# Per-query sum-of-squares matmuls widened to a full 128-column stationary operand, with a padded squares buffer

A Trainium2 kernel in raw Bass, reviewed for correctness before it was run.

## The reference

~~~python
import numpy as np
import jax
import jax.numpy as jnp
def _softmax(x, axis=-1):
    return jax.nn.softmax(x, axis=axis)
def _gelu(x):
    return jax.nn.gelu(x, approximate=True)
def _silu(x):
    return jax.nn.silu(x)
def _sigmoid(x):
    return jax.nn.sigmoid(x)
def _layernorm(x, axis=-1, eps=1e-05):
    m = jnp.mean(x, axis=axis, keepdims=True)
    v = jnp.var(x, axis=axis, keepdims=True)
    return (x - m) / jnp.sqrt(v + eps)
def _scatter_add(tgt, idx, src, axis=0):
    return tgt.at[idx].add(src)
def _segment_sum(src, seg, n):
    return jax.ops.segment_sum(src, seg, n)
kernel_name = 'mk_flamingo_gated_d1_seqx_r4_8085e8'
def setup_inputs(seed: int=0):
    np.random.seed(seed)
    _w = jnp.asarray
    def _rec_inputs():
        import jax
        import jax.numpy as jnp
        _rk = jax.random.key(seed)
        x = -0.0003929 + 0.9999 * jax.random.normal(jax.random.fold_in(_rk, 1), (32, 100, 512), jnp.float32)
        _lenS = 100 - jax.random.randint(jax.random.fold_in(_rk, 7), (32,), 0, max(1, 100 // 4) + 1, jnp.int32)
        _lenS2 = 361 - jax.random.randint(jax.random.fold_in(_rk, 8), (32,), 0, max(1, 361 // 4) + 1, jnp.int32)
        _ctx_1024P = jax.random.normal(jax.random.fold_in(_rk, 11), (32, 16, 256), jnp.float32)
        _ctx_1024c = jax.random.dirichlet(jax.random.fold_in(_rk, 511), 0.3 * jnp.ones((16,), jnp.float32), (32, 361))
        _ctx_1024t = jnp.einsum('bsk,bkd->bsd', _ctx_1024c, _ctx_1024P)
        _ctx_1024t = _ctx_1024t * jax.lax.rsqrt(jnp.mean(jnp.square(_ctx_1024t)) + 1e-12) * 0.953939
        ctx_1024 = 0.000227908 + 0.99994 * (_ctx_1024t + 0.3 * jax.random.normal(jax.random.fold_in(_rk, 611), (32, 361, 256), jnp.float32))
        _g = jax.random.normal(jax.random.fold_in(_rk, 9001), (2, 1), jnp.float32)
        _g = jnp.sign(_g) * jnp.maximum(jnp.abs(_g), 1.0) + (_g == 0) * 1.0
        g_xattn = _g[0]
        g_ffn = _g[1]
        return (x, ctx_1024, g_xattn, g_ffn)
    x, ctx_1024, g_xattn, g_ffn = _rec_inputs()
    def _L0_xattn_setup():
        import jax, jax.numpy as jnp
        import numpy as np
        EPS = 1e-05
        def rmsnorm(x, g, eps=EPS):
            var = jnp.mean(jnp.square(x), axis=-1, keepdims=True)
            return x * jax.lax.rsqrt(var + eps) * g
        key = jax.random.key(seed)
        ks = jax.random.split(key, 8)
        B, Sq, Skv = (2, 1024, 128)
        dim, cdim, H, D = (512, 256, 16, 128)
        inner = H * D
        s = lambda f: 1.0 / np.sqrt(f)
        return {'hidden_states': jax.random.normal(ks[0], (B, Sq, dim), jnp.float32), 'encoder_hidden_states': jax.random.normal(ks[1], (B, Skv, cdim), jnp.float32), 'Wq': jax.random.normal(ks[2], (dim, inner), jnp.float32) * s(dim), 'Wk': jax.random.normal(ks[3], (cdim, inner), jnp.float32) * s(cdim), 'Wv': jax.random.normal(ks[4], (cdim, inner), jnp.float32) * s(cdim), 'Wo': jax.random.normal(ks[5], (inner, dim), jnp.float32) * s(inner), 'gq': jnp.ones((D,), jnp.float32), 'gk': jnp.ones((D,), jnp.float32)}
    _L0_xattn_all = _L0_xattn_setup()
    _L0_xattn_in = {k: v for k, v in _L0_xattn_all.items() if k in ('Wq', 'Wk', 'Wv', 'Wo', 'gq', 'gk')}
    del _L0_xattn_all
    def _L0_ffn_setup():
        import jax, jax.numpy as jnp
        import numpy as np
        EPS = 1e-05
        def _weight_quant(w):
            scale = jnp.clip(jnp.mean(jnp.abs(w)), EPS, None)
            wq = jnp.clip(jnp.round(w / scale), -1.0, 1.0) * scale
            return w + jax.lax.stop_gradient(wq - w)
        def _act_quant(x):
            scale = 127.0 / jnp.clip(jnp.max(jnp.abs(x), axis=-1, keepdims=True), EPS, None)
            xq = jnp.clip(jnp.round(x * scale), -128.0, 127.0) / scale
            return x + jax.lax.stop_gradient(xq - x)
        def _bitlinear(x, w):
            return jnp.einsum('...i,oi->...o', _act_quant(x), _weight_quant(w))
        key = jax.random.key(seed)
        k1, k2, k3, k4 = jax.random.split(key, 4)
        d_model, d_ffn = (512, 2048)
        B, S = (4, 512)
        x = jax.random.normal(k1, (B, S, d_model), dtype=jnp.float32)
        w_gate = jax.random.normal(k2, (d_ffn, d_model), dtype=jnp.float32) * d_model ** (-0.5)
        w_up = jax.random.normal(k3, (d_ffn, d_model), dtype=jnp.float32) * d_model ** (-0.5)
        w_down = jax.random.normal(k4, (d_model, d_ffn), dtype=jnp.float32) * d_ffn ** (-0.5)
        return {'x': x, 'w_gate': w_gate, 'w_up': w_up, 'w_down': w_down}
    _L0_ffn_all = _L0_ffn_setup()
    _L0_ffn_in = {k: v for k, v in _L0_ffn_all.items() if k in ('w_gate', 'w_up', 'w_down')}
    del _L0_ffn_all
    return {'x': x, 'ctx_1024': ctx_1024, 'g_xattn': g_xattn, 'g_ffn': g_ffn, 'L0_xattn_Wq': _L0_xattn_in['Wq'], 'L0_xattn_Wk': _L0_xattn_in['Wk'], 'L0_xattn_Wv': _L0_xattn_in['Wv'], 'L0_xattn_Wo': _L0_xattn_in['Wo'], 'L0_xattn_gq': _L0_xattn_in['gq'], 'L0_xattn_gk': _L0_xattn_in['gk'], 'L0_ffn_w_gate': _L0_ffn_in['w_gate'], 'L0_ffn_w_up': _L0_ffn_in['w_up'], 'L0_ffn_w_down': _L0_ffn_in['w_down']}
def reference(x, ctx_1024, g_xattn, g_ffn, L0_xattn_Wq, L0_xattn_Wk, L0_xattn_Wv, L0_xattn_Wo, L0_xattn_gq, L0_xattn_gk, L0_ffn_w_gate, L0_ffn_w_up, L0_ffn_w_down):
    import jax
    import jax.numpy as jnp
    def _L0_xattn_ref(hidden_states, encoder_hidden_states, Wq, Wk, Wv, Wo, gq, gk):
        import jax, jax.numpy as jnp
        import numpy as np
        EPS = 1e-05
        def rmsnorm(x, g, eps=EPS):
            var = jnp.mean(jnp.square(x), axis=-1, keepdims=True)
            return x * jax.lax.rsqrt(var + eps) * g
        B, Sq, _ = hidden_states.shape
        Skv = encoder_hidden_states.shape[1]
        D = gq.shape[0]
        H = Wq.shape[1] // D
        scale = 1.0 / np.sqrt(D)
        q = (hidden_states @ Wq).reshape(B, Sq, H, D)
        k = (encoder_hidden_states @ Wk).reshape(B, Skv, H, D)
        v = (encoder_hidden_states @ Wv).reshape(B, Skv, H, D)
        q = rmsnorm(q, gq)
        k = rmsnorm(k, gk)
        scores = jnp.einsum('bqhd,bkhd->bhqk', q, k) * scale
        attn = jax.nn.softmax(scores, axis=-1)
        out = jnp.einsum('bhqk,bkhd->bqhd', attn, v)
        out = out.reshape(B, Sq, H * D)
        return out @ Wo
    def _L0_ffn_ref(x, w_gate, w_up, w_down):
        import jax, jax.numpy as jnp
        import numpy as np
        EPS = 1e-05
        def _weight_quant(w):
            scale = jnp.clip(jnp.mean(jnp.abs(w)), EPS, None)
            wq = jnp.clip(jnp.round(w / scale), -1.0, 1.0) * scale
            return w + jax.lax.stop_gradient(wq - w)
        def _act_quant(x):
            scale = 127.0 / jnp.clip(jnp.max(jnp.abs(x), axis=-1, keepdims=True), EPS, None)
            xq = jnp.clip(jnp.round(x * scale), -128.0, 127.0) / scale
            return x + jax.lax.stop_gradient(xq - x)
        def _bitlinear(x, w):
            return jnp.einsum('...i,oi->...o', _act_quant(x), _weight_quant(w))
        gate = _bitlinear(x, w_gate)
        up = _bitlinear(x, w_up)
        return _bitlinear(jax.nn.silu(gate) * up, w_down)
    x = x + jnp.tanh(g_xattn[0]) * _L0_xattn_ref(_layernorm(x, axis=-1), ctx_1024, L0_xattn_Wq, L0_xattn_Wk, L0_xattn_Wv, L0_xattn_Wo, L0_xattn_gq, L0_xattn_gk)
    x = x + jnp.tanh(g_ffn[0]) * _L0_ffn_ref(_layernorm(x, axis=-1), L0_ffn_w_gate, L0_ffn_w_up, L0_ffn_w_down)
    return x
_drawn_inputs = setup_inputs
def setup_inputs(seed=0):
    import zlib
    import numpy as np
    out = dict(_drawn_inputs(seed))
    spreads = {'L0_xattn_gq': (1.0, 0.2), 'L0_xattn_gk': (1.0, 0.569)}
    factors = {}
    for name, (base, spread) in spreads.items():
        noise = np.random.default_rng([zlib.crc32(name.encode()), seed]).standard_normal(out[name].shape)
        drawn = base * np.exp(spread * noise) if base else spread * noise
        out[name] = jnp.asarray(drawn.astype(out[name].dtype))
    for name, factor in factors.items():
        out[name] = (out[name] * factor).astype(out[name].dtype)
    return out
~~~

## The kernel before

This version passed the check below.

Parts that the change does not touch are left out, as marked.

~~~python
import concourse.bass as bass
from concourse import mybir
from contextlib import ExitStack
F32 = mybir.dt.float32
BF16 = mybir.dt.bfloat16
ALU = mybir.AluOpType
ACT = mybir.ActivationFunctionType
AX_X = mybir.AxisListType.X
EPS = 1e-5
ROUND = 1.5 * 2.0 ** 23
QMAX = 127.0
def started(value):
    return not isinstance(value, int) or value > 0
def product(pe, out, w_hi, w_lo, m_hi, m_lo, first, last):
    pe.matmul(out, w_hi, m_hi, start=first, stop=False)
    pe.matmul(out, w_hi, m_lo, start=False, stop=False)
    return pe.matmul(out, w_lo, m_hi, start=False, stop=last)
def attention_block(nc, x, ctx, g_xattn, wq, wk, wv, wo, gq, gk, x1, wk_split, wq_split, w_scale, w_ffn, w_tern):
    B, SQ, DM = x.shape
    _, SK, DC = ctx.shape
    D = gq.shape[0]
    INNER = wq.shape[1]
    H = INNER // D
    P = 128
    PAIRS = B // 2
    QT = 2 * SQ
    G = 4
    NG = H // G
    UNITS = 2 * NG
    CM = DM // P
    CC = DC // P
    KVT = -(-SK // P)
    KV = [min(P, SK - t * P) for t in range(KVT)]
    SKP = SK + SK % 2
    SKF = KVT * P
    SQR = -(-SQ // 16) * 16
    NT = DM // P
    TWO = 2
    QD = G // TWO
    YB = NT // TWO
    PIECE = INNER // 2
    MATRICES, W_COLS = w_ffn.shape[0] // P, w_ffn.shape[1]
    CHUNKS = 16
    CHUNK = W_COLS // CHUNKS
    SUM_PAIR, TERN_PAIR = 1, 8
    assert (TERN_PAIR - SUM_PAIR - 1) * UNITS >= MATRICES * CHUNKS <= (PAIRS - 1 - TERN_PAIR) * UNITS
    ctx_rows = ctx.rearrange("b s d -> (b s) d")
    x_rows = x.rearrange("b s d -> (b s) d")
    def shared_uses(first, last):
        order = []
        if first:
            order += [("x", 0), ("x", 1)]
            for u in (UNITS - 3, UNITS - 1):
                order += [("q", u, k) for k in range(QD)] + [("qss", u)]
            order += [("m", UNITS, 0), ("m", UNITS, 1)]
        for u in [] if first else range(1, UNITS, 2):
            v = u + 1
            if more_queries(u, last):
                order += [("q", u, 0)]
            if more_queries(u, last):
                order += [("q", u, 1)]
# ... lines 62 to 80 left out
    AT_FIRST = {k: n for n, k in enumerate(shared_uses(True, False))}
    AT_LOOP = {k: n for n, k in enumerate(shared_uses(False, False))}
    AT_LAST = {k: n for n, k in enumerate(shared_uses(False, True))}
    USES = len(AT_LOOP)
# ... lines 85 to 107 left out
    with ExitStack() as stack:
        def sb(name, shape, dt):
            return stack.enter_context(nc.sbuf_tensor(name, shape, dt))
        def sem(name):
            return stack.enter_context(nc.semaphore(name))
        wk_hi, wk_lo = wk_split[:, 0, :, :], wk_split[:, 1, :, :]
        wq_hi, wq_lo = wq_split[:, 0, :, :], wq_split[:, 1, :, :]
        wv_hi, wv_lo = sb("wv_hi", [P, CC, INNER], BF16), sb("wv_lo", [P, CC, INNER], BF16)
        wo_hi, wo_lo = sb("wo_hi", [P, H, DM], BF16), sb("wo_lo", [P, H, DM], BF16)
        early = sb("early", [P, 3 * PIECE], F32)
        prob = early[0:SQ, 0:2 * G * SK].rearrange("p (b h s) -> p b h s", b=2, h=G)
        pT = sb("pT", [P, 2, QD, 2, TWO, KVT, SQR], BF16)
        uT = sb("uT", [P, 2, CC, G, QT], BF16)
        uT_hi, uT_lo = uT[:, 0, :, :, :], uT[:, 1, :, :, :]
        lent_p = pT[:, :, :, :, :, :, :].rearrange("p b k a h t q -> p (b k a h t q)").bitcast(F32)
        lent_u = uT[:, :, :, :, :].rearrange("p a c h q -> p (a c h q)").bitcast(F32)
        slots = [early[:, k * PIECE:(k + 1) * PIECE] for k in range(3)]
        slots += [lent_p[:, k * PIECE:(k + 1) * PIECE] for k in range(2)] + [lent_u[:, 0:PIECE]]
        STAGES = len(slots)
        khat, ksq = sb("khat", [P, 2, G * D], F32), sb("ksq", [P, 2, G * D], F32)
        ctx_early = khat[:, :, :].rearrange("p a n -> p (a n)")[:, 0:KVT * DC].rearrange("p (t d) -> p t d", t=KVT)
        ksplit = sb("ksplit", [P, KVT, 2, G * D], BF16)
        kT = sb("kT", [P, 2, 2, G, SKF], BF16)
        ctx_raw = sb("ctx_raw", [P, KVT, DC], F32)
        nat = sb("nat", [P, 2, 2, KVT, 2, DC], BF16)
        ctxT = sb("ctxT", [P, 2, 2, CC, SKF], BF16)
        xin = sb("xin", [SQ, 2, DM], F32)
        xT_hi, xT_lo = sb("xT_hi", [P, CM, QT], BF16), sb("xT_lo", [P, CM, QT], BF16)
        qT_hi, qT_lo = sb("qT_hi", [P, 2, G, QT], BF16), sb("qT_lo", [P, 2, G, QT], BF16)
        qsq, qsq_split = sb("qsq", [P, TWO, QT], F32), sb("qsq_split", [P, 2, G, QT], BF16)
        qsq_hi, qsq_lo = qsq_split[:, 0, :, :], qsq_split[:, 1, :, :]
        psplit = sb("psplit", [SQR, QD, 2, TWO, SKF], BF16)
        oT_hi, oT_lo = sb("oT_hi", [P, G, QT], BF16), sb("oT_lo", [P, G, QT], BF16)
        assert NT == G
        yT = qsq_split[:, :, :, :].rearrange("p a h q -> p (a h q)").bitcast(F32).rearrange("p (m q) -> p m q", m=NT)
        xres = sb("xres", [SQ, 2, DM], F32)
        w_raw, w_out = sb("w_raw", [P, CHUNK], F32), sb("w_out", [P, CHUNK], BF16)
        w_abs, w_part = sb("w_abs", [P, MATRICES, CHUNKS], F32), sb("w_part", [P, MATRICES], F32)
        w_ones, w_inv = early[:, 2 * G * SK:2 * G * SK + P], sb("w_inv", [P, MATRICES], F32)
        ident, ones = sb("ident", [P, P], F32), sb("ones", [P, 2], BF16)
        minus_half, zeros = sb("minus_half", [P, 2 * G], F32), sb("zeros", [P, P], BF16)
        g_row = sb("g_row", [P, 3], F32)
        gqk, gate = sb("gqk", [P, 1], F32), sb("gate", [P, 1], F32)
        ln_st, ln_mv = sb("ln_st", [SQ, 2, 6], F32), sb("ln_mv", [SQ, 2, 2], F32)
        ln_var, ln_rstd = sb("ln_var", [SQ, 2], F32), sb("ln_rstd", [SQ, 2], F32)
        kss, kvar, krs = (sb(n, [P, 2, G], F32) for n in ("kss", "kvar", "krs"))
        qvar, qrs = sb("qvar", [SQ, 2 * G], F32), sb("qrs", [SQ, 2, 2 * G], F32)
        nmax, nbias = sb("nmax", [SQ, 2, G], F32), sb("nbias", [SQ, 2, G], F32)
        den, rden = sb("den", [SQ, 2, G], F32), sb("rden", [SQ, 2, G], F32)
        def bank(name):
            return stack.enter_context(nc.psum_tensor(name, [P, 512], F32))
        keys_ps = [bank(f"keys_ps{n}") for n in range(2)]
        score_ps = [bank(f"score_ps{n}") for n in range(2)]
        shared_ps = [bank(f"shared_ps{n}") for n in range(2)]
        y_ps = [bank(f"y_ps{n}") for n in range(YB)]
        w_in = [sem(f"w_in{n}") for n in range(STAGES)]
        w_hi_done, w_lo_done = sem("w_hi_done"), sem("w_lo_done")
        consts_ready, ident_zero, small_in = sem("consts_ready"), sem("ident_zero"), sem("small_in")
        gqk_ready, gate_ready = sem("gqk_ready"), sem("gate_ready")
        ctx_in = [sem(f"ctx_in{b}") for b in range(2)]
        x_in = [sem(f"x_in{b}") for b in range(2)]
        xres_in = [sem(f"xres_in{b}") for b in range(2)]
        x1_out = [sem(f"x1_out{b}") for b in range(2)]
        nat_hi_done, nat_ready, nat_zero = sem("nat_hi_done"), sem("nat_ready"), sem("nat_zero")
        ctxT_in = [sem(f"ctxT_in{b}") for b in range(2)]
        ln_st_done, ln_mv_done = sem("ln_st_done"), sem("ln_mv_done")
        ln_var_done, ln_rstd_done, xhat_ready = sem("ln_var_done"), sem("ln_rstd_done"), sem("xhat_ready")
        keys_done, ksq_done, kss_done = sem("keys_done"), sem("ksq_done"), sem("kss_done")
        kvar_done, krs_done, khat_done = sem("kvar_done"), sem("krs_done"), sem("khat_done")
        k_hi_done, k_lo_done = sem("k_hi_done"), sem("k_lo_done")
        kT_in = [sem(f"kT_in{b}") for b in range(2)]
        scored, nmax_done, nbias_done = sem("scored"), sem("nmax_done"), sem("nbias_done")
        exp_done, rden_done = sem("exp_done"), sem("rden_done")
        p_hi_done, p_lo_done = sem("p_hi_done"), sem("p_lo_done")
        pT_in = [sem(f"pT_in{b}") for b in range(2)]
        shared_done, shared_free = sem("shared_done"), sem("shared_free")
        xT_hi_done, u_hi_done = sem("xT_hi_done"), sem("u_hi_done")
        q_hi_done, q_sq_done, o_hi_done = sem("q_hi_done"), sem("q_sq_done"), sem("o_hi_done")
        q_sqhi_done, q_sqlo_done = sem("q_sqhi_done"), sem("q_sqlo_done")
        qrs_done, y_done, y_free, p_zero = sem("qrs_done"), sem("y_done"), sem("y_free"), sem("p_zero")
        y_turned, y_added = sem("y_turned"), sem("y_added")
        w_raw_in, w_summed, w_ones_ready, w_part_done, w_total_done = (
            sem(n) for n in ("w_raw_in", "w_summed", "w_ones_ready", "w_part_done", "w_total_done"))
        w_scale_done, w_inv_done, w_scaled, w_clipped, w_rounded, w_tern_out, w_tern_in = (
            sem(n) for n in ("w_scale_done", "w_inv_done", "w_scaled", "w_clipped", "w_rounded", "w_tern_out", "w_tern_in"))
        pieces = []
        for w, hi, lo, n in ((wk, wk_hi, wk_lo, CC), (wq, wq_hi, wq_lo, CM), (wv, wv_hi, wv_lo, CC)):
            for c in range(n):
                for cols in (slice(a, a + PIECE) for a in range(0, INNER, PIECE)):
                    pieces.append((w[c * P:(c + 1) * P, cols], hi[:, c, cols], lo[:, c, cols]))
            if hi is wk_hi:
                WK_PIECES = len(pieces)
            if hi is wq_hi:
                WQ_PIECES = len(pieces)
        wo_heads = wo.rearrange("(h p) n -> p h n", p=P)
        PER = PIECE // DM
        for h in range(0, H, PER):
            pieces.append((wo_heads[:, h:h + PER, :], wo_hi[:, h:h + PER, :], wo_lo[:, h:h + PER, :]))
        def staged(n, like):
            s = slots[n % STAGES]
            return s if len(like.shape) == 2 else s.rearrange("p (h n) -> p h n", h=PER)
        block = stack.enter_context(nc.Block())
        @block.sync
        def _(sp):
# ... lines 212 to 266 left out
            def chunk_at(n):
                return slice(n // CHUNKS * P, (n // CHUNKS + 1) * P), slice(n % CHUNKS * CHUNK, (n % CHUNKS + 1) * CHUNK)
            def load_chunk(i, u):
                n, m = sum_chunk_of(i, u), tern_chunk_of(i, u)
# ... lines 271 to 285 left out
            def load_ternary(u):
# ... lines 287 to 291 left out
                for m, part, parts in {4: ((0, 0, 4),), 5: ((0, 1, 4),), 6: ((0, 2, 4), (0, 3, 4), (1, 0, 4)),
                                       7: ((1, 1, 4), (1, 2, 4), (1, 3, 4)), 8: ((2, 0, 2), (2, 1, 2))}.get(u, ()):
                    if m == 2 and part == 0:
                        sp.wait_ge(keys_done, tile(PAIRS - 1, UNITS - 1, KVT - 1) + 1)
                    cols = slice(part * (W_COLS // parts), (part + 1) * (W_COLS // parts))
                    dst = gate_up[:, m, cols] if m < 2 else down[:, cols]
                    sp.dma_start(dst, w_tern[m * P:(m + 1) * P, cols]).then_inc(w_tern_in, 16)
# ... lines 299 to 334 left out
        def _(eng):
            pe = nc.tensor
            def shared_bank(i, key):
                n, k = use(i, key)
# ... lines 339 to 341 left out
            def keys(i, u, t):
# ... lines 343 to 346 left out
                if started(n - 1):
                    eng.wait_ge(khat_done, n - 1)
                cols = slice(t * P, t * P + KV[t])
                for c in range(CC):
                    last = product(pe, keys_ps[(u + t) % 2][0:KV[t], :], ctxT[:, b, 0, c, cols], ctxT[:, b, 1, c, cols],
                                   wk_hi[:, c, hg * G * D:(hg + 1) * G * D], wk_lo[:, c, hg * G * D:(hg + 1) * G * D],
                                   c == 0, c == CC - 1)
                last.then_inc(keys_done, 1)
            def scores(i, u, h):
# ... lines 356 to 359 left out
                if started(n - 1):
                    eng.wait_ge(exp_done, n - 1)
                qs = slice(b * SQ, (b + 1) * SQ)
                product(pe, score_ps[h % 2][0:SQ, 0:SK], qT_hi[:, g, h, qs], qT_lo[:, g, h, qs],
                        kT[:, b, 0, h, 0:SK], kT[:, b, 1, h, 0:SK], True, True).then_inc(scored, 1)
            def mixed(i, u, c, par):
                v = u % UNITS
                b, r = v % 2, par if u < UNITS else 1 - par
                ps = shared_bank(i, ("m", u, c))
                if c == 0:
                    eng.wait_ge(nat_ready, ((i + u // UNITS) * 2 + b + 1) * KVT)
                    eng.wait_ge(pT_in[b], probs_turned(i, u))
                for t in range(KVT):
                    cols, rows = slice(c * P, (c + 1) * P), slice(0, KV[t])
                    last = product(pe, ps[:, 0:G * SQ], nat[rows, r, b, t, 0, cols], nat[rows, r, b, t, 1, cols],
                                   pT[rows, b, :, 0, :, t, 0:SQ], pT[rows, b, :, 1, :, t, 0:SQ], t == 0, t == KVT - 1)
                last.then_inc(shared_done, 1)
            def turn_x(i, b):
                ps = shared_bank(i, ("x", b))
                eng.wait_ge(xhat_ready, (i + 1) * 2 + b + 1)
                for c in range(CM):
                    last = pe.transpose(ps[:, c * SQ:(c + 1) * SQ], xin[:, b, c * P:(c + 1) * P], ident[0:SQ, 0:SQ])
                last.then_inc(shared_done, 1)
            def queries(i, u, k):
                hg = (u + 3) // 2
                ps = shared_bank(i, ("q", u, k))
                if hg == NG and k == 0:
                    eng.wait_ge(shared_free, use(i, ("x", 1))[0] + 1)
                for j in range(TWO):
                    h = hg % NG * G + k * TWO + j
                    for c in range(CM):
                        last = product(pe, ps[:, j * QT:(j + 1) * QT], wq_hi[:, c, h * D:(h + 1) * D],
                                       wq_lo[:, c, h * D:(h + 1) * D], xT_hi[:, c, :], xT_lo[:, c, :],
                                       c == 0, c == CM - 1)
                last.then_inc(shared_done, 1)
            def query_squares(i, u):
                ps = shared_bank(i, ("qss", u))
                eng.wait_ge(q_sqlo_done, i * (NG * QD) + ((u + 3) // 2 + 1) * QD)
                for b in range(2):
                    for h in range(G):
                        out, qs = ps[0:SQ, b * G + h:b * G + h + 1], slice(b * SQ, (b + 1) * SQ)
                        pe.matmul(out, qsq_hi[:, h, qs], ones[:, 0:1], start=True, stop=False)
                        last = pe.matmul(out, qsq_lo[:, h, qs], ones[:, 0:1], start=False, stop=True)
                last.then_inc(shared_done, 1)
            def heads_out(i, u, k):
                hg = (u - 2) // 2
                ps = shared_bank(i, ("o", u, k))
                if k == 0:
                    eng.wait_ge(shared_free, use(i, ("m", u - 1, CC - 1))[0] + 1)
                for j in range(TWO):
                    h = k * TWO + j
                    cols = slice((hg * G + h) * D, (hg * G + h + 1) * D)
                    for c in range(CC):
                        last = product(pe, ps[:, j * QT:(j + 1) * QT], wv_hi[:, c, cols], wv_lo[:, c, cols],
                                       uT_hi[:, c, h, :], uT_lo[:, c, h, :], c == 0, c == CC - 1)
                last.then_inc(shared_done, 1)
            def project(i, u, m):
                hg = (u - 2) // 2
                out = y_ps[m // TWO][:, m % TWO * QT:(m % TWO + 1) * QT]
                if hg == 0 and m % TWO == 0:
                    eng.wait_ge(y_added, i * 2 + 1)
                    if i == TERN_PAIR - 1:
                        eng.wait_ge(w_scale_done, 1)
                    pe.matmul(y_ps[m // TWO][:, 0:TWO * QT], zeros[:, :], wk_hi[:, 0, 0:TWO * QT],
                              start=True, stop=False)
                for h in range(G):
                    if m == 0 and h % TWO == 0:
                        eng.wait_ge(shared_free, use(i, ("o", u, h // TWO))[0] + 1)
                    last = product(pe, out, wo_hi[:, hg * G + h, m * P:(m + 1) * P],
                                   wo_lo[:, hg * G + h, m * P:(m + 1) * P], oT_hi[:, h, :], oT_lo[:, h, :],
                                   False, hg == NG - 1 and h == G - 1 and m % TWO == TWO - 1)
                if hg == NG - 1 and m % TWO == TWO - 1:
                    last.then_inc(y_done, 1)
            def turn_y(i, b):
                eng.wait_ge(y_free, (i + 1) * YB)
                for m in range(NT):
                    last = pe.transpose(y_ps[b][0:SQ, m * P:(m + 1) * P], yT[:, m, b * SQ:(b + 1) * SQ], ident[:, :])
                last.then_inc(y_turned, 1)
            def weight_totals(i):
                eng.wait_ge(w_ones_ready, 1)
                eng.wait_ge(w_part_done, 1)
                eng.wait_ge(y_added, i * 2 + 1)
                pe.matmul(y_ps[0][:, 0:MATRICES], w_ones[:, :], w_part[:, :], start=True,
                          stop=True).then_inc(w_total_done, 1)
            def first_turn(i, u):
                keys(i, u + 2, 0), keys(i, u + 2, 1)
# ... lines 446 to 515 left out
        def _(eng):
# ... lines 517 to 551 left out
            def queries_square(i, u, k):
                n, p = use(i, ("q", u, k))
                ps, heads = shared_ps[p][:, 0:TWO * QT].rearrange("p (h q) -> p h q", h=TWO), slice(k * TWO, (k + 1) * TWO)
                eng.wait_ge(shared_done, n + 1)
                if started(i * (NG * QD) + (u + 3) // 2 * QD + k):
                    eng.wait_ge(q_sqlo_done, i * (NG * QD) + (u + 3) // 2 * QD + k)
                act.activation(qsq[:, :, :], ps, ACT.Square).then_inc(q_sq_done, 1)
                act.activation(qsq_hi[:, heads, :], ps, ACT.Square).then_inc(q_sqhi_done, 1)
            def queries_hi(i, u, k):
                n, p = use(i, ("q", u, k))
                g, heads = (u + 3) // 2 % 2, slice(k * TWO, (k + 1) * TWO)
                eng.wait_ge(shared_done, n + 1)
                ps = shared_ps[p][:, 0:TWO * QT].rearrange("p (h q) -> p h q", h=TWO)
                act.activation(qT_hi[:, g, heads, :], ps, ACT.Copy, scale=gqk[:, 0:1]).then_inc(q_hi_done, 1)
            def heads_out_hi(i, u, k):
                n, p = use(i, ("o", u, k))
                eng.wait_ge(shared_done, n + 1)
                copy(oT_hi[:, k * TWO:(k + 1) * TWO, :],
                     shared_ps[p][:, 0:TWO * QT].rearrange("p (h q) -> p h q", h=TWO)).then_inc(o_hi_done, 1)
            def weight_chunk(i, u):
                n, m = sum_chunk_of(i, u), tern_chunk_of(i, u)
# ... lines 573 to 686 left out
        def _(eng):
# ... lines 688 to 704 left out
            def row_max(i, u, h):
                b = u % 2
                eng.wait_ge(scored, head(i, u, h) + 1)
                dve.tensor_reduce(nmax[:, b, h:h + 1], score_ps[h % 2][0:SQ, 0:SK], AX_X, ALU.max,
                                  negate=True).then_inc(nmax_done, 1)
            def row_bias(i, u, h):
                v = u % UNITS
# ... lines 712 to 727 left out
            def mixed_lo(i, u, c):
                n, k = use(i, ("m", u, c))
                eng.wait_ge(u_hi_done, i * (UNITS * CC) + (u * CC + c + 1))
                cols = slice((u % 2) * SQ, (u % 2 + 1) * SQ)
                low(uT_lo[:, c, :, cols], shared_ps[k][:, 0:G * SQ].rearrange("p (h q) -> p h q", h=G),
                    uT_hi[:, c, :, cols]).then_inc(shared_free, 1)
            def turn_x_lo(i, b):
                n, k = use(i, ("x", b))
                eng.wait_ge(xT_hi_done, (i + 1) * 2 + b + 1)
                cols = slice(b * SQ, (b + 1) * SQ)
                low(xT_lo[:, :, cols], shared_ps[k][:, 0:CM * SQ].rearrange("p (c q) -> p c q", c=CM),
                    xT_hi[:, :, cols]).then_inc(shared_free, 1)
# ... lines 740 to 748 left out
            def queries_lo(i, u, k):
                n, p = use(i, ("q", u, k))
                g, heads = (u + 3) // 2 % 2, slice(k * TWO, (k + 1) * TWO)
                eng.wait_ge(q_hi_done, i * (NG * QD) + ((u + 3) // 2 * QD + k + 1))
                dve.scalar_tensor_tensor(out=qT_lo[:, g, heads, :],
                                         in0=shared_ps[p][:, 0:TWO * QT].rearrange("p (h q) -> p h q", h=TWO),
                                         scalar=gqk[:, 0:1], in1=qT_hi[:, g, heads, :], op0=ALU.mult,
                                         op1=ALU.subtract).then_inc(shared_free, 1)
# ... lines 757 to 763 left out
            def heads_out_lo(i, u, k):
                n, p = use(i, ("o", u, k))
                eng.wait_ge(o_hi_done, i * (NG * QD) + ((u - 2) // 2 * QD + k + 1))
                low(oT_lo[:, k * TWO:(k + 1) * TWO, :],
                    shared_ps[p][:, 0:TWO * QT].rearrange("p (h q) -> p h q", h=TWO),
                    oT_hi[:, k * TWO:(k + 1) * TWO, :]).then_inc(shared_free, 1)
            def project_out(i, k):
                eng.wait_ge(y_done, i * YB + k + 1)
                dve.tensor_copy(yT[:, k * TWO:(k + 1) * TWO, :],
                                y_ps[k][:, 0:TWO * QT].rearrange("p (h q) -> p h q", h=TWO)).then_inc(y_free, 1)
            def residual(i, b):
                eng.wait_ge(y_turned, i * 2 + (b + 1))
# ... lines 776 to 915 left out
        def _(eng):
            pool = nc.gpsimd
            def key_scale(i, u, t):
                k, n = (u + t) % 2, tile(i, u, t)
                eng.wait_ge(kss_done, n + 1)
                pool.tensor_scalar(kvar[0:KV[t], k, :], kss[0:KV[t], k, :], 1.0 / D, EPS,
                                   ALU.mult, ALU.add).then_inc(kvar_done, 1)
                eng.wait_ge(kvar_done, n + 1)
                pool.tensor_tensor(krs[0:KV[t], k, :], kvar[0:KV[t], k, :], minus_half[0:KV[t], 0:G],
                                   ALU.pow).then_inc(krs_done, 1)
            def keys_lo(i, u, t):
                eng.wait_ge(k_hi_done, tile(i, u, t) + 1)
                pool.tensor_tensor(ksplit[0:KV[t], t, 1, :], khat[0:KV[t], (u + t) % 2, :], ksplit[0:KV[t], t, 0, :],
                                   ALU.subtract).then_inc(k_lo_done, 1)
            def query_squares_lo(i, u, k):
                heads = slice(k * TWO, (k + 1) * TWO)
                n = i * (NG * QD) + ((u + 3) // 2 * QD + k + 1)
                eng.wait_ge(q_sq_done, n)
                eng.wait_ge(q_sqhi_done, n)
                pool.tensor_tensor(qsq_lo[:, heads, :], qsq[:, :, :], qsq_hi[:, heads, :],
                                   ALU.subtract).then_inc(q_sqlo_done, 1)
            def query_scale(i, u):
                n, k = use(i, ("qss", u))
                eng.wait_ge(shared_free, n + 1)
                pool.tensor_tensor(qrs[:, (u + 3) // 2 % 2, :], qvar[:, :], minus_half[0:SQ, 0:2 * G],
                                   ALU.pow).then_inc(qrs_done, 1)
            def deviation(i, b):
                n = (i + 1) * 2 + b + 1
                eng.wait_ge(ln_mv_done, n)
                pool.tensor_scalar(ln_var[:, b:b + 1], ln_mv[:, b, 1:2], EPS, None,
                                   ALU.add).then_inc(ln_var_done, 1)
                eng.wait_ge(ln_var_done, n)
                pool.tensor_tensor(ln_rstd[:, b:b + 1], ln_var[:, b:b + 1], minus_half[0:SQ, 0:1],
                                   ALU.pow).then_inc(ln_rstd_done, 1)
            def split_ctx(j, b, t, par, raw):
                n = (j * 2 + b) * KVT + t
                if t == 0:
                    eng.wait_ge(ctx_in[b], (j + 1) * 32)
                    if not (isinstance(j, int) and j == 0):
                        eng.wait_ge(shared_done, use(j - 1, ("m", 1, CC - 1))[0] + 1)
                pool.tensor_copy(nat[0:KV[t], par, b, t, 0, :], raw[0:KV[t], t, :]).then_inc(nat_hi_done, 1)
                eng.wait_ge(nat_hi_done, n + 1)
                pool.tensor_tensor(nat[0:KV[t], par, b, t, 1, :], raw[0:KV[t], t, :], nat[0:KV[t], par, b, t, 0, :],
                                   ALU.subtract).then_inc(nat_ready, 1)
            def round_chunk(i, u):
                m = tern_chunk_of(i, u)
                if (i, u) == (SUM_PAIR, 1):
                    eng.wait_ge(w_lo_done, len(pieces))
                    pool.memset(w_ones[:, :], 1.0).then_inc(w_ones_ready, 1)
                if m is not None:
                    eng.wait_ge(w_scaled, m + 1)
                    pool.tensor_scalar(w_raw[:, :], w_raw[:, :], ROUND + 1.0, ROUND - 1.0,
                                       ALU.min, ALU.max).then_inc(w_clipped, 1)
                    if m > 0:
                        eng.wait_ge(w_tern_out, m * 16)
                    eng.wait_ge(w_clipped, m + 1)
                    pool.tensor_scalar(w_out[:, :], w_raw[:, :], -ROUND, 1.0, ALU.add, ALU.mult).then_inc(w_rounded, 1)
            def first_turn(i, u):
                key_scale(i, u + 2, 0), key_scale(i, u + 2, 1), keys_lo(i, u + 2, 0)
                key_scale(i, u + 2, 2), keys_lo(i, u + 2, 1), keys_lo(i, u + 2, 2)
            def two_turns(i, u):
# ... lines 977 to 1001 left out
                if kv:
                    key_scale(i, v + 2, 1), keys_lo(i, v + 2, 0)
                if new_ctx:
                    split_ctx(i + 1, b, 1, 1 - par, ctx_raw)
                if kv:
                    key_scale(i, v + 2, 2)
                if u == 1 and not last:
                    deviation(i, 0)
                if kv:
                    keys_lo(i, v + 2, 1), keys_lo(i, v + 2, 2)
                round_chunk(i, v)
                if new_ctx:
                    split_ctx(i + 1, b, 2, 1 - par, ctx_raw)
            pool.memset(ident[:, :], 0.0).then_inc(ident_zero, 1)
            pool.memset(ones[:, :], 1.0).then_inc(consts_ready, 1)
            pool.memset(minus_half[:, :], -0.5).then_inc(consts_ready, 1)
            pool.memset(ksplit[:, KVT - 1, :, :], 0.0).then_inc(consts_ready, 1)
            pool.memset(nat[:, :, :, KVT - 1, :, :], 0.0).then_inc(nat_zero, 1)
            eng.wait_ge(nat_zero, 1)
            eng.wait_ge(ident_zero, 1)
            pool.affine_select(out=ident[:, :], in_=ident[:, :], compare_op=ALU.not_equal, fill=1.0, base=0,
                               pattern=[[-1, P]], channel_multiplier=1).then_inc(consts_ready, 1)
            pool.memset(zeros[:, :], 0.0).then_inc(p_zero, 1)
            pool.memset(psplit[:, :, :, :, :], 0.0).then_inc(p_zero, 1)
            eng.wait_ge(p_zero, 2)
            eng.wait_ge(consts_ready, 4)
            eng.sem_inc(consts_ready, 2)
            for b, raw in enumerate((ctx_raw, ctx_early)):
                for t in range(KVT):
                    split_ctx(0, b, t, 0, raw)
            deviation(-1, 0), deviation(-1, 1)
            for u in range(UNITS, UNITS + 2):
                key_scale(-1, u, 0), key_scale(-1, u, 1), keys_lo(-1, u, 0)
                key_scale(-1, u, 2), keys_lo(-1, u, 1), keys_lo(-1, u, 2)
            for u in (UNITS - 3, UNITS - 1):
                query_squares_lo(-1, u, 0), query_squares_lo(-1, u, 1)
                query_scale(-1, u)
            first_turn(-1, UNITS)
            for i in range(PAIRS):
                for u in range(1, UNITS, 2):
                    two_turns(i, u)
def ffn_block(nc, x1, g_ffn, wk_split, wq_split, wscale, out):
    TOK, DM = x1.shape
    P = 128
    F = wq_split.shape[3]
    TILES = TOK // P
    CM, FT = DM // P, F // P
    CH = 512
    FC = F // CH
    OB = CH // P
    HB = 2 * OB
    HG = FT // HB
    HALF = HB * P
    assert TOK % P == 0 and TILES % 2 == 1 and TILES > 5 and HG == 2
    TURNS = (TILES - 5) // 2
    with ExitStack() as stack:
        def sb(name, shape, dt):
            return stack.enter_context(nc.sbuf_tensor(name, shape, dt))
        def sem(name):
            return stack.enter_context(nc.semaphore(name))
# ... lines 1062 to 1080 left out
        def bank(name, dt=F32):
            return stack.enter_context(nc.psum_tensor(name, [P, 2048 // mybir.dt.size(dt)], dt))
# ... lines 1083 to 1150 left out
        def _(eng):
            pool = nc.gpsimd
            pool.memset(minus_half[:, :], -0.5).then_inc(consts_ready, 1)
            eng.wait_ge(consts_ready, 1)
            def deviation(t):
                eng.wait_ge(mv_done, t + 1)
                eng.sem_inc(pool_passed, 1)
                pool.tensor_scalar(var[:, :], mv[:, 1:2], EPS, None, ALU.add).then_inc(var_done, 1)
                eng.wait_ge(var_done, t + 1)
                pool.tensor_tensor(rstd[:, :], var[:, :], minus_half[:, :], ALU.pow).then_inc(rstd_done, 1)
            def step(t, s, ahead):
                if ahead >= 4:
# ... lines 1163 to 1167 left out
        def _(eng):
            pe = nc.tensor
            def gate_up(t, s):
                eng.wait_ge(xqT_in[s], (t - s) * 8 + 16)
                for f in range(FC):
                    for w, ps, free, done in ((gT, gate_ps, sil_done, gate_done), (uT, up_ps, hid_done, up_done)):
                        if started(t * FC + (f - 1)):
                            eng.wait_ge(free, t * FC + (f - 1))
                        for c in range(CM):
                            last = pe.matmul(ps[f % 2][:, :], xqT[:, s, c, :], w[:, c, f * CH:(f + 1) * CH],
                                             start=c == 0, stop=c == CM - 1)
                        last.then_inc(done, 1)
            def down(t, s):
                eng.wait_ge(res_done, t + 1)
                for f in range(FT):
                    if f % HB == 0:
                        eng.wait_ge(hT_in[s][f // HB], (t - s) * 8 + 16)
                    last = pe.matmul(down_ps[s][:, :], hT[:, s, f, :], dT[:, f, :], start=f == 0, stop=f == FT - 1)
                last.then_inc(down_done, 1)
            def step(t, s, ahead):
# ... lines 1188 to 1194 left out
        def _(eng):
# ... lines 1196 to 1211 left out
            def quantise(t, s, a):
                cols = slice(a * HALF, (a + 1) * HALF)
                eng.wait_ge(hinv_done, t + 1)
                act.activation(hid[:, s, cols], hid[:, s, cols], ACT.Copy, bias=ROUND,
                               scale=hinv[:, s:s + 1]).then_inc(hq_done, 1)
            def cast_hidden(t, s, a):
                cols = slice(a * HALF, (a + 1) * HALF)
                eng.wait_ge(hq_done, t * 2 + (a + 1))
                if isinstance(t, int) and t >= 2:
# ... lines 1221 to 1257 left out
        def _(eng):
# ... lines 1259 to 1265 left out
            def x_quant(t, s):
# ... lines 1267 to 1270 left out
                dve.tensor_reduce(xmax[:, :], xin[:, s, :], AX_X, ALU.max,
                                  apply_absolute_value=True).then_inc(xmax_done, 1)
                eng.wait_ge(xmax_done, t + 1)
                dve.tensor_scalar(xstep[:, :], xmax[:, :], EPS, 1.0 / QMAX, ALU.max, ALU.mult).then_inc(xstep_done, 1)
# ... lines 1275 to 1281 left out
            def hidden(t, s):
# ... lines 1283 to 1285 left out
                for f in range(FC):
                    cols = slice(f * CH, (f + 1) * CH)
                    eng.wait_ge(up_done, t * FC + (f + 1))
                    eng.wait_ge(sil_done, t * FC + (f + 1))
# ... lines 1290 to 1292 left out
                    dve.tensor_reduce(hmaxs[:, f:f + 1], hid[:, s, cols], AX_X, ALU.max,
                                      apply_absolute_value=True).then_inc(hmaxs_done, 1)
            def hidden_scale(t, s):
                eng.wait_ge(hmaxs_done, (t + 1) * FC)
# ... lines 1297 to 1337 left out
def build(nc, x, ctx, g_xattn, g_ffn, wq, wk, wv, wo, gq, gk, w_ffn, out):
    B, SQ, DM = x.shape
    P, INNER = 128, wq.shape[1]
    x1 = nc.dram_tensor("x1_rows", [B * SQ, DM], F32, kind="Internal").ap()
    w_tern = nc.dram_tensor("w_tern", list(w_ffn.shape), BF16, kind="Internal").ap()
    with ExitStack() as stack:
        wk_split = stack.enter_context(nc.sbuf_tensor("wk_split", [P, 2, wk.shape[0] // P, INNER], BF16))
        wq_split = stack.enter_context(nc.sbuf_tensor("wq_split", [P, 2, wq.shape[0] // P, INNER], BF16))
        w_scale = stack.enter_context(nc.sbuf_tensor("w_scale", [P, w_ffn.shape[0] // P], F32))
        attention_block(nc, x, ctx, g_xattn, wq, wk, wv, wo, gq, gk, x1, wk_split, wq_split, w_scale, w_ffn, w_tern)
        ffn_block(nc, x1, g_ffn, wk_split, wq_split, w_scale, out.rearrange("b s d -> (b s) d"))
_INS = ["x", "ctx_1024", "g_xattn", "g_ffn", "L0_xattn_Wq", "L0_xattn_Wk", "L0_xattn_Wv", "L0_xattn_Wo",
        "L0_xattn_gq", "L0_xattn_gk"]
_FFN = ["L0_ffn_w_gate", "L0_ffn_w_up", "L0_ffn_w_down"]
def kernel(**inputs):
# ... lines 1353 to 1357 left out
    for name in _INS:
        a = np.ascontiguousarray(inputs[name])
        arrays[f"in_{name}"] = a
        args.append(nc.dram_tensor(f"in_{name}", a.shape, mybir.dt.from_np(a.dtype), kind="ExternalInput").ap())
# ... lines 1362 to 1364 left out
    args.append(nc.dram_tensor("in_ffn", w.shape, mybir.dt.from_np(w.dtype), kind="ExternalInput").ap())
    out = nc.dram_tensor("out", inputs["x"].shape, F32, kind="ExternalOutput").ap()
# ... lines 1367 to 1370 left out
~~~

## The change

The per-query sums of squares are computed by using 100-column slices of the squares buffer as the stationary operand against a column of ones. The change widens each slice to 128 columns, so that every load is a full-width bf16 weight load and can take the fast path. The extra 28 output rows are ignored. Each plane of `qsq_split` gets a tail of `PAD` columns, zeroed once at start-up, so that the last slice stays inside its plane. The fp32 view `yT`, which borrows this buffer, is rebuilt over the new layout.

~~~diff
--- before.py
+++ after.py
@@ -33,8 +33,9 @@
     KV = [min(P, SK - t * P) for t in range(KVT)]
     SKP = SK + SK % 2
     SKF = KVT * P
     SQR = -(-SQ // 16) * 16
+    PAD = -(-(P - SQ) // 16) * 16
     NT = DM // P
     TWO = 2
     QD = G // TWO
     YB = NT // TWO
@@ -133,14 +134,15 @@
         ctxT = sb("ctxT", [P, 2, 2, CC, SKF], BF16)
         xin = sb("xin", [SQ, 2, DM], F32)
         xT_hi, xT_lo = sb("xT_hi", [P, CM, QT], BF16), sb("xT_lo", [P, CM, QT], BF16)
         qT_hi, qT_lo = sb("qT_hi", [P, 2, G, QT], BF16), sb("qT_lo", [P, 2, G, QT], BF16)
-        qsq, qsq_split = sb("qsq", [P, TWO, QT], F32), sb("qsq_split", [P, 2, G, QT], BF16)
-        qsq_hi, qsq_lo = qsq_split[:, 0, :, :], qsq_split[:, 1, :, :]
+        qsq, qsq_split = sb("qsq", [P, TWO, QT], F32), sb("qsq_split", [P, 2, G * QT + PAD], BF16)
+        qsq_hi, qsq_lo = (qsq_split[:, a, 0:G * QT].rearrange("p (h q) -> p h q", h=G) for a in range(2))
         psplit = sb("psplit", [SQR, QD, 2, TWO, SKF], BF16)
         oT_hi, oT_lo = sb("oT_hi", [P, G, QT], BF16), sb("oT_lo", [P, G, QT], BF16)
         assert NT == G
-        yT = qsq_split[:, :, :, :].rearrange("p a h q -> p (a h q)").bitcast(F32).rearrange("p (m q) -> p m q", m=NT)
+        yT = qsq_split[:, :, :].rearrange("p a n -> p (a n)").bitcast(F32)[:, 0:NT * QT].rearrange(
+            "p (m q) -> p m q", m=NT)
         xres = sb("xres", [SQ, 2, DM], F32)
         w_raw, w_out = sb("w_raw", [P, CHUNK], F32), sb("w_out", [P, CHUNK], BF16)
         w_abs, w_part = sb("w_abs", [P, MATRICES, CHUNKS], F32), sb("w_part", [P, MATRICES], F32)
         w_ones, w_inv = early[:, 2 * G * SK:2 * G * SK + P], sb("w_inv", [P, MATRICES], F32)
@@ -182,9 +184,9 @@
         pT_in = [sem(f"pT_in{b}") for b in range(2)]
         shared_done, shared_free = sem("shared_done"), sem("shared_free")
         xT_hi_done, u_hi_done = sem("xT_hi_done"), sem("u_hi_done")
         q_hi_done, q_sq_done, o_hi_done = sem("q_hi_done"), sem("q_sq_done"), sem("o_hi_done")
-        q_sqhi_done, q_sqlo_done = sem("q_sqhi_done"), sem("q_sqlo_done")
+        q_sqhi_done, q_sqlo_done, sq_zero = sem("q_sqhi_done"), sem("q_sqlo_done"), sem("sq_zero")
         qrs_done, y_done, y_free, p_zero = sem("qrs_done"), sem("y_done"), sem("y_free"), sem("p_zero")
         y_turned, y_added = sem("y_turned"), sem("y_added")
         w_raw_in, w_summed, w_ones_ready, w_part_done, w_total_done = (
             sem(n) for n in ("w_raw_in", "w_summed", "w_ones_ready", "w_part_done", "w_total_done"))
@@ -396,11 +398,11 @@
                 ps = shared_bank(i, ("qss", u))
                 eng.wait_ge(q_sqlo_done, i * (NG * QD) + ((u + 3) // 2 + 1) * QD)
                 for b in range(2):
                     for h in range(G):
-                        out, qs = ps[0:SQ, b * G + h:b * G + h + 1], slice(b * SQ, (b + 1) * SQ)
-                        pe.matmul(out, qsq_hi[:, h, qs], ones[:, 0:1], start=True, stop=False)
-                        last = pe.matmul(out, qsq_lo[:, h, qs], ones[:, 0:1], start=False, stop=True)
+                        out, qs = ps[:, b * G + h:b * G + h + 1], slice(h * QT + b * SQ, h * QT + b * SQ + P)
+                        pe.matmul(out, qsq_split[:, 0, qs], ones[:, 0:1], start=True, stop=False)
+                        last = pe.matmul(out, qsq_split[:, 1, qs], ones[:, 0:1], start=False, stop=True)
                 last.then_inc(shared_done, 1)
             def heads_out(i, u, k):
                 hg = (u - 2) // 2
                 ps = shared_bank(i, ("o", u, k))
@@ -1022,8 +1024,10 @@
             pool.affine_select(out=ident[:, :], in_=ident[:, :], compare_op=ALU.not_equal, fill=1.0, base=0,
                                pattern=[[-1, P]], channel_multiplier=1).then_inc(consts_ready, 1)
             pool.memset(zeros[:, :], 0.0).then_inc(p_zero, 1)
             pool.memset(psplit[:, :, :, :, :], 0.0).then_inc(p_zero, 1)
+            pool.memset(qsq_split[:, :, G * QT:], 0.0).then_inc(sq_zero, 1)
+            eng.wait_ge(sq_zero, 1)
             eng.wait_ge(p_zero, 2)
             eng.wait_ge(consts_ready, 4)
             eng.sem_inc(consts_ready, 2)
             for b, raw in enumerate((ctx_raw, ctx_early)):
~~~

## The check

The check is the build for the chip, then a run in the instruction-level simulator with its race detector on. The run must end, and the outputs must be finite and agree with the reference within bounds. The ways it can end:

A. it passes
B. a data race: two accesses to the same memory (SBUF, PSUM or DRAM) that nothing orders, a PSUM bank conflict among them
C. a semaphore race: a wait that different increments can meet, or an increment or clear that is not ordered with a wait and can change what the wait sees
D. deadlock or hang: instructions wait on each other for ever, whether the build finds the cycle, the simulator stops, or the run times out
E. NaN or inf turns up in an output or on the way
F. wrong values: finite, but they differ from the reference by more than the check allows
G. a read of memory that was never written or still holds another tile's data, or an access out of bounds
H. the build refuses the kernel: no space, an operand or instruction that the hardware rules do not allow, or a check of the builder such as low-precision accumulation
I. the chip stops the program with an error

## The review, before the run

Sizes: SQ=100, QT=200, G=NT=4, G·QT=800 and PAD=32. `qsq_split` is therefore [128, 2, 832] bf16.

**Bounds.** The widest read is h=3, b=1: `slice(h * QT + b * SQ, h * QT + b * SQ + P)` = 700..828, inside 832. Every other slice runs only into columns of the next batch or head. All of those are written before `eng.wait_ge(q_sqlo_done, ...)` passes, because that wait counts both QD halves.

**First use of the pad.** Pool clears `qsq_split[:, :, G * QT:]` and waits on `sq_zero` before any `query_squares_lo`. PE waits on `q_sqlo_done`, so the memset is ordered before the first read. `sq_zero` has one increment and one wait.

**Alias with `yT` (least trusted).** Before the change, `yT` covered exactly the two planes of 800. It is now the flattened 1664 bf16 elements viewed as 832 fp32, cut to `[:, 0:NT * QT]`. That is bf16 elements 0..1599: plane 0 entire with its pad (800..831), then plane 1 columns 0..767. Plane 1's pad, flat 1632..1663, is untouched.

`project_out(i, 1)` writes `yT[:, 2:4, :]`, fp32 columns 400..799. Columns 400..415 of that range are plane 0's pad. Nothing clears the pad again: the ACT and Pool writes go through `qsq_hi`/`qsq_lo`, which stop at 800, and the memset runs once.

From pair 0's first output onward, the h=3, b=1 hi matmul reads columns 800..827 as bf16, which are 14 fp32 values of y per partition. The upper halves are ordinary numbers. The lower halves are mantissa bits, and about one in 256 has an all-ones bf16 exponent, which is NaN or Inf. With 14·128 = 1792 lower halves per pair, about seven such values are expected each pair. Large random exponents can also overflow the sum.

These values reach only output rows 100..127 of column 7. `query_scale` uses `qvar[SQ, ...]`, and later users of the bank overwrite it with `start=True`. The final output should therefore stay right. A simulator that checks instruction operands or results for finiteness would still stop at this matmul.

**Races on the pad.** `turn_y` waits on `y_free` on PE before later `query_squares`, so the DVE write precedes the PE read. The next `project_out` waits on `y_done`, raised by later PE matmuls, so the old read precedes the new write. Elsewhere `yT` occupies a subset of what it aliased before.

**PSUM.** The output grows from 100 to 128 rows in the same bank, still owned through `shared_bank`. 100 rows already touched all four quadrants, so the region cleared by `start=True` is unchanged. Each column's two-matmul group closes before the next opens.

**SBUF space.** Summing the `sb` calls plus the three tensors in `build` gives about 212,460 bytes per partition. Rounding each tensor to 32 bytes gives about 212,704. The Trainium skill's SBUF page puts the usable space near 208 KiB, or 212,992 bytes. The change adds 128 bytes. It is tight but appears to fit.

**Operands.** The stationary operand is [128,128] bf16 at unit step, the moving operand is `ones[:, 0:1]`, and the output is [128,1] fp32. All are legal. The bitcast follows the pattern used for `lent_u`. The fp32 start stays aligned, and 832 is even.

**Numerics.** Rows 0..99 contract the same data as before, so their values do not change.

**Deadlock.** No new cross-engine wait is added.

The doubt that remains is whether non-finite values in discarded rows are caught. The code zeroes pads that it reads (`nat`, `ksplit`, `psplit`), which suggests that clean contents matter even where results are thrown away.

Chances: A 27%, B 3%, C 1%, D 1%, E 60%, F 2%, G 3%, H 3%, I 0%.

Forecast: E

## The result

The version produced NaN or inf.

~~~text
NonfiniteError: qsq_split has 9 nan elements, 0.054931640625%
~~~

## The repair

A later version passed the same check. Against the failing version:

~~~diff
--- before.py
+++ after.py
@@ -129,25 +129,25 @@
         ctx_early = khat[:, :, :].rearrange("p a n -> p (a n)")[:, 0:KVT * DC].rearrange("p (t d) -> p t d", t=KVT)
         ksplit = sb("ksplit", [P, KVT, 2, G * D], BF16)
         kT = sb("kT", [P, 2, 2, G, SKF], BF16)
         ctx_raw = sb("ctx_raw", [P, KVT, DC], F32)
         nat = sb("nat", [P, 2, 2, KVT, 2, DC], BF16)
         ctxT = sb("ctxT", [P, 2, 2, CC, SKF], BF16)
         xin = sb("xin", [SQ, 2, DM], F32)
         xT_hi, xT_lo = sb("xT_hi", [P, CM, QT], BF16), sb("xT_lo", [P, CM, QT], BF16)
         qT_hi, qT_lo = sb("qT_hi", [P, 2, G, QT], BF16), sb("qT_lo", [P, 2, G, QT], BF16)
-        qsq, qsq_split = sb("qsq", [P, TWO, QT], F32), sb("qsq_split", [P, 2, G * QT + PAD], BF16)
-        qsq_hi, qsq_lo = (qsq_split[:, a, 0:G * QT].rearrange("p (h q) -> p h q", h=G) for a in range(2))
+        qsq, qsq_split = sb("qsq", [P, TWO, QT], F32), sb("qsq_split", [P, 2 * G * QT + PAD], BF16)
+        qsq_hi, qsq_lo = (qsq_split[:, a * G * QT:(a + 1) * G * QT].rearrange("p (h q) -> p h q", h=G)
+                          for a in range(2))
         psplit = sb("psplit", [SQR, QD, 2, TWO, SKF], BF16)
         oT_hi, oT_lo = sb("oT_hi", [P, G, QT], BF16), sb("oT_lo", [P, G, QT], BF16)
         assert NT == G
-        yT = qsq_split[:, :, :].rearrange("p a n -> p (a n)").bitcast(F32)[:, 0:NT * QT].rearrange(
-            "p (m q) -> p m q", m=NT)
+        yT = qsq_split[:, 0:2 * G * QT].bitcast(F32).rearrange("p (m q) -> p m q", m=NT)
         xres = sb("xres", [SQ, 2, DM], F32)
         w_raw, w_out = sb("w_raw", [P, CHUNK], F32), sb("w_out", [P, CHUNK], BF16)
         w_abs, w_part = sb("w_abs", [P, MATRICES, CHUNKS], F32), sb("w_part", [P, MATRICES], F32)
         w_ones, w_inv = early[:, 2 * G * SK:2 * G * SK + P], sb("w_inv", [P, MATRICES], F32)
         ident, ones = sb("ident", [P, P], F32), sb("ones", [P, 2], BF16)
         minus_half, zeros = sb("minus_half", [P, 2 * G], F32), sb("zeros", [P, P], BF16)
         g_row = sb("g_row", [P, 3], F32)
         gqk, gate = sb("gqk", [P, 1], F32), sb("gate", [P, 1], F32)
         ln_st, ln_mv = sb("ln_st", [SQ, 2, 6], F32), sb("ln_mv", [SQ, 2, 2], F32)
@@ -393,21 +393,21 @@
                         last = product(pe, ps[:, j * QT:(j + 1) * QT], wq_hi[:, c, h * D:(h + 1) * D],
                                        wq_lo[:, c, h * D:(h + 1) * D], xT_hi[:, c, :], xT_lo[:, c, :],
                                        c == 0, c == CM - 1)
                 last.then_inc(shared_done, 1)
             def query_squares(i, u):
                 ps = shared_bank(i, ("qss", u))
                 eng.wait_ge(q_sqlo_done, i * (NG * QD) + ((u + 3) // 2 + 1) * QD)
                 for b in range(2):
                     for h in range(G):
-                        out, qs = ps[:, b * G + h:b * G + h + 1], slice(h * QT + b * SQ, h * QT + b * SQ + P)
-                        pe.matmul(out, qsq_split[:, 0, qs], ones[:, 0:1], start=True, stop=False)
-                        last = pe.matmul(out, qsq_split[:, 1, qs], ones[:, 0:1], start=False, stop=True)
+                        out, hi, lo = ps[:, b * G + h:b * G + h + 1], h * QT + b * SQ, (G + h) * QT + b * SQ
+                        pe.matmul(out, qsq_split[:, hi:hi + P], ones[:, 0:1], start=True, stop=False)
+                        last = pe.matmul(out, qsq_split[:, lo:lo + P], ones[:, 0:1], start=False, stop=True)
                 last.then_inc(shared_done, 1)
             def heads_out(i, u, k):
                 hg = (u - 2) // 2
                 ps = shared_bank(i, ("o", u, k))
                 if k == 0:
                     eng.wait_ge(shared_free, use(i, ("m", u - 1, CC - 1))[0] + 1)
                 for j in range(TWO):
                     h = k * TWO + j
                     cols = slice((hg * G + h) * D, (hg * G + h + 1) * D)
@@ -1019,19 +1019,19 @@
             pool.memset(minus_half[:, :], -0.5).then_inc(consts_ready, 1)
             pool.memset(ksplit[:, KVT - 1, :, :], 0.0).then_inc(consts_ready, 1)
             pool.memset(nat[:, :, :, KVT - 1, :, :], 0.0).then_inc(nat_zero, 1)
             eng.wait_ge(nat_zero, 1)
             eng.wait_ge(ident_zero, 1)
             pool.affine_select(out=ident[:, :], in_=ident[:, :], compare_op=ALU.not_equal, fill=1.0, base=0,
                                pattern=[[-1, P]], channel_multiplier=1).then_inc(consts_ready, 1)
             pool.memset(zeros[:, :], 0.0).then_inc(p_zero, 1)
             pool.memset(psplit[:, :, :, :, :], 0.0).then_inc(p_zero, 1)
-            pool.memset(qsq_split[:, :, G * QT:], 0.0).then_inc(sq_zero, 1)
+            pool.memset(qsq_split[:, 2 * G * QT:], 0.0).then_inc(sq_zero, 1)
             eng.wait_ge(sq_zero, 1)
             eng.wait_ge(p_zero, 2)
             eng.wait_ge(consts_ready, 4)
             eng.sem_inc(consts_ready, 2)
             for b, raw in enumerate((ctx_raw, ctx_early)):
                 for t in range(KVT):
                     split_ctx(0, b, t, 0, raw)
             deviation(-1, 0), deviation(-1, 1)
             for u in range(UNITS, UNITS + 2):
~~~

## Which parts matter

Each of these was run through the same check:

- only the part of the repair at lines 138 to 139 (from `qsq, qsq_split = sb("qsq", [P, TWO, QT], F32), sb("qsq_split", [P, 2, `) of the failing version: was refused by the build ("IndexError: too many indices for AP: access pattern is 2-dimensional, but 3 were indexed /   line 1372, in kernel: build(nc, *args, out) /   line 1352, in build: attention_block(nc, x, ctx, g_xattn, wq, wk, wv, wo, gq, gk, x1, wk_split, wq_split, w_scale, w_ffn, w_tern)")
- only the part of the repair at lines 143 to 144 (from `yT = qsq_split[:, :, :].rearrange("p a n -> p (a n)").bitcast(F32)[:, `) of the failing version: was refused by the build ("IndexError: slice (Some(0), Some(1600), None) for dimension 1 is out of range [0, 2] for [128, 2, 832] /   line 1370, in kernel: build(nc, *args, out) /   line 1350, in build: attention_block(nc, x, ctx, g_xattn, wq, wk, wv, wo, gq, gk, x1, wk_split, wq_split, w_scale, w_ffn, w_tern)")
- only the part of the repair at lines 402 to 404 (from `out, qs = ps[:, b * G + h:b * G + h + 1], slice(h * QT + b * SQ, h * Q`) of the failing version: was refused by the build ("IndexError: slice (Some(0), Some(128), None) for dimension 1 is out of range [0, 2] for [128, 2, 832] /   line 1351, in build: attention_block(nc, x, ctx, g_xattn, wq, wk, wv, wo, gq, gk, x1, wk_split, wq_split, w_scale, w_ffn, w_tern) /   line 336, in attention_block: @block.tensor")
- only the part of the repair at lines 1028 to 1028 (from `pool.memset(qsq_split[:, :, G * QT:], 0.0).then_inc(sq_zero, 1)`) of the failing version: was refused by the build ("IndexError: slice (Some(1600), None, None) for dimension 1 is out of range [0, 2] for [128, 2, 832] /   line 1371, in kernel: build(nc, *args, out) /   line 1351, in build: attention_block(nc, x, ctx, g_xattn, wq, wk, wv, wo, gq, gk, x1, wk_split, wq_split, w_scale, w_ffn, w_tern)")
- the repair without its part at lines 138 to 139 (from `qsq, qsq_split = sb("qsq", [P, TWO, QT], F32), sb("qsq_split", [P, 2, `) of the failing version: was refused by the build ("IndexError: slice (Some(0), Some(1600), None) for dimension 1 is out of range [0, 2] for [128, 2, 832] /   line 1370, in kernel: build(nc, *args, out) /   line 1350, in build: attention_block(nc, x, ctx, g_xattn, wq, wk, wv, wo, gq, gk, x1, wk_split, wq_split, w_scale, w_ffn, w_tern)")
- the repair without its part at lines 143 to 144 (from `yT = qsq_split[:, :, :].rearrange("p a n -> p (a n)").bitcast(F32)[:, `) of the failing version: was refused by the build ("IndexError: too many indices for AP: access pattern is 2-dimensional, but 3 were indexed /   line 1372, in kernel: build(nc, *args, out) /   line 1352, in build: attention_block(nc, x, ctx, g_xattn, wq, wk, wv, wo, gq, gk, x1, wk_split, wq_split, w_scale, w_ffn, w_tern)")

## Why

**The fault.** The new padding is cleared once, but the rebuilt `yT` view covers part of it and writes there later.

With SQ=100, QT is 200, G and NT are 4, and PAD is 32. `qsq_split` is [128, 2, 832] bf16, so plane 0's pad is flat elements 800..831 and plane 1 begins at 832.

The view flattens both planes, pad included: `qsq_split[:, :, :].rearrange("p a n -> p (a n)").bitcast(F32)[:, 0:NT * QT]`. That is 800 fp32, or flat bf16 elements 0..1599. All of plane 0's pad lies inside, as fp32 columns 400..415. Plane 1's pad, flat 1632..1663, lies outside.

**Order of events.**
- Pool clears both pads at start-up with `pool.memset(qsq_split[:, :, G * QT:], 0.0)`.
- `project_out` with k=1 writes `yT[:, 2:4, :]`, fp32 columns 400..799. The first 16 of these columns fall on plane 0's pad.
- The squares are rewritten through `qsq_hi` and `qsq_lo`, which stop at column 800. Nothing clears the pad again.
- `query_squares` at h=3, b=1 reads hi-plane columns 700..827. Columns 800..827 are 14 fp32 values of y per partition, read as bf16.

The low half of an fp32 value is mantissa bits. If those bits are evenly spread, as a bf16 it has an all-ones exponent about once in 256. With 14·128 = 1792 low halves, about seven NaN or Inf are expected.

**The message.** 9 is 0.054931640625% of 16384 = 128·128, which is one 128-column stationary operand. Nine elements fit mantissa bits. Every other slice reads squares rewritten before the `q_sqlo_done` wait; the lo slice at h=3, b=1 also reads plane 1's pad, which stays zero.

**The repair.** The layout becomes [128, 2·G·QT + PAD], with the planes adjacent and one pad after both. `yT = qsq_split[:, 0:2 * G * QT]` ends at 1600 and no longer touches the pad.

The hi slice 700..827 now runs into lo-plane columns 0..27. Those are finite and current, because the same wait covers both halves. The lo slice 1500..1627 runs into the pad at 1600..1631, which stays zero. This cures the fault: no operand of these matmuls holds reinterpreted bits any more.

The declaration and the `yT` line carry the cure. The matmul addresses and the memset follow the new shape, and the memset also clears the new pad that the lo slice reads.

**What the runs of parts decide.** Each part alone was refused by the build, as were the two shown reductions of the repair, all over indices or slices that did not fit the shape. They show that the edits depend on one another. They do not isolate the cause, which rests on the arithmetic.

**Not settled.** The message names neither the columns nor the trip. A repair that keeps two padded planes and moves `yT` off the pads was not run.

## On a chip

By the code, the results should survive: the bad values are stationary columns that feed only output rows 100..127 of one column, since a matmul is `lhsT.T @ rhs` (the Trainium skill, "TensorE: Matmul & The Clock Gate"), and `qvar` has SQ=100 partitions. Nothing shown says that the chip objects to NaN in an operand, so the harm appears confined to the checker. No chip run is shown.

## The review in hindsight

The review forecast E and named the cause. The deciding step was turning the `yT` view into flat element numbers: "plane 0 entire with its pad (800..831)". It then noticed that `project_out` with k=1 writes fp32 columns 400..799, that nothing clears the pad again, and that the h=3, b=1 hi slice reads columns 800..827.

Its estimate of about seven non-finite values is close to the nine reported. Its argument that the discarded rows would not spoil the output holds by the code, though the report names no output and so does not test it. It left open whether an operand check would stop the run. The result settles that: the check names `qsq_split`, an operand, not an output.

The 27% on A rested on that open question. The code alone could not close it.

## What to carry to other kernels

When padding is added to a buffer that is also viewed under another shape or dtype, recompute in flat elements what the view covers. A flatten that includes an inner pad shifts the alias onto it, and a one-time clear does not survive later writes through the view. fp32 data reread as bf16 can yield NaN, at a rate that can be estimated when the low mantissa bits are evenly spread, and this check stops on a non-finite operand of a non-transpose matmul even where the result rows appear to be discarded. Padding placed after everything the view covers is out of reach of writes through that view; check every other writer of the buffer as well.
